# Conditioned token mixing, quantised low-rank gated FFN, convolution and fp8 FFN

A Trainium2 kernel in raw Bass, and a series of changes to it. Each change is traced through the code, then its result is given.

Each engine runs its own instruction stream, and named semaphores order every hand-over between them. For each of four 512-token tiles, `condition(t)` multiplies `x_nat` by the block-diagonal `mix` into four PSUM banks; the vector engine's `split_mixed` adds the bias row, and high and low parts are kept for the float32r matmuls. Quantised gate, up and down products with low-rank corrections follow, and the result is added back into `x_nat`. Each 128-token group is then split into the two planes of `stage`, stored to the DRAM tensor `turned`, reloaded into one of four `xt` buffers and convolved. A last feed-forward layer rounds activations and weights to the fp8 grid and writes through a ring of four output buffers.

## The inputs

The reference program's inputs, by name, type and shape:

~~~text
x: float32 [64, 32, 512]
cond_128: float32 [64, 128]
fside_S_0: float32 [32]
L0_cond_W0: float32 [128, 128]
L0_cond_b0: float32 [128]
L0_cond_W1: float32 [128, 128]
L0_cond_b1: float32 [128]
L0_cond_W2: float32 [128, 8]
L0_cond_b2: float32 [8]
L0_cond_weight: float32 [8, 32, 32, 1]
L0_cond_bias_k: float32 [8, 32]
L0_ffn_gate_q: int32 [1376, 512]
L0_ffn_gate_scale: float32 [1376]
L0_ffn_gate_A: float32 [512, 32]
L0_ffn_gate_B: float32 [32, 1376]
L0_ffn_up_q: int32 [1376, 512]
L0_ffn_up_scale: float32 [1376]
L0_ffn_up_A: float32 [512, 32]
L0_ffn_up_B: float32 [32, 1376]
L0_ffn_down_q: int32 [512, 1376]
L0_ffn_down_scale: float32 [512]
L0_ffn_down_A: float32 [1376, 32]
L0_ffn_down_B: float32 [32, 512]
L1_cond_weight: float32 [32, 8, 9]
L1_cond_c_weight: float32 [32, 128]
L1_ffn_weight: float32 [512, 512]
~~~

## The kernel

This version passes the check below. Parts that the changes do not touch are left out, as marked.

~~~python
from contextlib import ExitStack
from concourse import mybir
F32 = mybir.dt.float32
F32R = mybir.dt.float32r
BF16 = mybir.dt.bfloat16
I32 = mybir.dt.int32
ACT = mybir.ActivationFunctionType
ALU = mybir.AluOpType
AX_X = mybir.AxisListType.X
P = 128
B, S, H = 64, 32, 512
TOKENS = B * S
I = 1376
R = 32
EXPERTS = 8
TAPS, PAD = 9, 4
CONV_GROUPS = 4
Q_ZERO, Q_STEP, LR_SCALE = 7.5, 0.005, 0.02
FP8_MAX, AMAX_MIN = 448.0, 1e-12
HC = H // P
IC = -(-I // P)
GROUPS = TOKENS // P
GB = P // S
TILE = 512
TILES = TOKENS // TILE
TG = TILE // P
PHASES = H // P
SHIFTS = 3
Q = 2 * GB
CG = S // CONV_GROUPS
STEPS = (1,) + (2,) * (GROUPS // 2 - 1) + (1,)
RING = 8
OUTS = 4
WARM = (4, 2, 1, 6, 1, 2)
LRC = R * I // P
MIX_BANK, BIAS_BANK = 5, 4
FIRST_BANK = (6, 3, 7, MIX_BANK)
EARLY = 6
XT = 4
CONV_AFTER = (3, 3, 2, 8)
CONV_FROM = tuple(sum(CONV_AFTER[:j]) for j in range(TG))
XMAX, WMAX = PHASES * GROUPS, PHASES * GROUPS + 2
W_SPREAD = 5
W_EACH = 3
W_STEPS = 4
ROUND_SCALE, ROUND_MIN = 2.0 ** 20, 1.5 * 2.0 ** 14
COND_WIDTHS = (B, P, P, EXPERTS, 1, 1, EXPERTS)
COND_AT = tuple(sum(COND_WIDTHS[:n]) for n in range(len(COND_WIDTHS)))
COND_COLS = sum(COND_WIDTHS)
OB = P // S
def width(ic):
    return min(P, I - ic * P)
def build(nc, x, cond_pack, cond_w, bias_k, gate_q, up_q, gate_s, up_s,
          lr_a, lr_b, down_q, down_s, down_a, down_b, conv_w, ctx_w, fside, ffn_w,
          batch_mask, ident_in, sel_in, turned, bias_row, lr_b_rows, out):
    with ExitStack() as ctx:
        def sb(name, shape, dt, stack=ctx):
            return stack.enter_context(nc.sbuf_tensor(name, shape, dt))
        def sem(name):
            return ctx.enter_context(nc.semaphore(name))
        ps = ctx.enter_context(nc.psum_tensor("ps", [P, 8, 512], F32))
        x_nat = sb("x_nat", [P, GROUPS, H], F32)
        conv_wt = sb("conv_wt", [P, SHIFTS, 2, P], F32R)
        ctx_rhs = sb("ctx_rhs", [P, GB, S], F32R)
        ctx_pick = sb("ctx_pick", [P, GROUPS], F32R)
        stage = sb("stage", [P, 2, H], F32R)
        diag = sb("diag", [P, P], F32)
        ident = sb("ident", [P, P], F32)
# ... lines 69 to 142 left out
        conv_part = b_buf
        ffn_f = mix[:].rearrange("p g q -> p (g q)")
        ffn_q = agg_b[:, 0:TOKENS // 2].bitcast(BF16)
        w_abs16 = agg_b[:, TOKENS // 2:TOKENS // 2 + H // 2].bitcast(BF16)
# ... lines 147 to 161 left out
        const_set = sem("const_set")
        mix_zero = sem("mix_zero")
        h0_mm, h0_act = sem("h0_mm"), sem("h0_act")
        h1_mm, h1_act = sem("h1_mm"), sem("h1_act")
        logit_mm = sem("logit_mm")
        soft = sem("soft")
        exp_done = sem("exp_done")
        att_tr = sem("att_tr")
        att_ready = sem("att_ready")
        mix_mm = sem("mix_mm")
        mix_ready, mix_saved, mix_rest = sem("mix_ready"), sem("mix_saved"), sem("mix_rest")
        aggb_mm, aggb_ready = sem("aggb_mm"), sem("aggb_ready")
        row_mm, row_ready, row_stored, row_in = sem("row_mm"), sem("row_ready"), sem("row_stored"), sem("row_in")
        ctx_mm, ctx_sum, ctx_full = sem("ctx_mm"), sem("ctx_sum"), sem("ctx_full")
        ctx_hi, ctx_ready = sem("ctx_hi"), sem("ctx_ready")
        q_ready = sem("q_ready")
        scale_ready = sem("scale_ready")
        lra_hi, lra_ready = sem("lra_hi"), sem("lra_ready")
        lrb_hi, lrb_ready = sem("lrb_hi"), sem("lrb_ready")
        down_hi, down_ready = sem("down_hi"), sem("down_ready")
        conv_hi, conv_ready = sem("conv_hi"), sem("conv_ready")
        cond_mm = sem("cond_mm")
        xs_ready = sem("xs_ready")
        x1_hi_ready, x1_lo_ready = sem("x1_hi_ready"), sem("x1_lo_ready")
        p_mm, p_hi_ready, p_lo_ready = sem("p_mm"), sem("p_hi_ready"), sem("p_lo_ready")
        sel_mm, t4_hi_ready, t4_lo_ready = sem("sel_mm"), sem("t4_hi_ready"), sem("t4_lo_ready")
        q_mm, l_mm = sem("q_mm"), sem("l_mm")
        ag_ready, au_ready = sem("ag_ready"), sem("au_ready")
        g_ready, u_ready = sem("g_ready"), sem("u_ready")
        silu_ready, h_ready = sem("silu_ready"), sem("h_ready")
        h_hi_ready, h_lo_ready = sem("h_hi_ready"), sem("h_lo_ready")
        down_mm = sem("down_mm")
        pd_mm, pd_hi_ready, pd_lo_ready = sem("pd_mm"), sem("pd_hi_ready"), sem("pd_lo_ready")
        seld_mm = sem("seld_mm")
        t4d_hi_ready, t4d_lo_ready = sem("t4d_hi_ready"), sem("t4d_lo_ready")
        down_l_mm = sem("down_l_mm")
        yq_ready, y_ready, x2_ready = sem("yq_ready"), sem("y_ready"), sem("x2_ready")
        stage_hi_ready, stage_lo_ready = sem("stage_hi_ready"), sem("stage_lo_ready")
        stored = sem("stored")
        xt_in = [sem(f"xt_in{n}") for n in range(XT)]
        xt_zero = sem("xt_zero")
        conv_mm, part_out, z_ready = sem("conv_mm"), sem("part_out"), sem("z_ready")
        amax_ready = sem("amax_ready")
# ... lines 205 to 213 left out
        ffn_mm, o_act, o_dve = sem("ffn_mm"), sem("o_act"), sem("o_dve")
        slots = [("gate", ic) if m == 0 else ("up", ic) for ic in range(IC) for m in range(2)]
        slots += [("down", ic) for ic in range(IC)]
        def slot_width(n):
            kind, ic = slots[n]
            return H if kind == "down" else HC * width(ic)
        def slot(n):
            return x_nat[:, GROUPS - RING + n % RING, 0:slot_width(n)].bitcast(I32)
        def slot_dram(n):
            kind, ic = slots[n]
            a = {"gate": gate_q, "up": up_q, "down": down_q}[kind]
            return a[:, H * ic:H * ic + slot_width(n)]
        def slot_weights(n):
            kind, ic = slots[n]
            w = {"gate": gate_w[:], "up": up_w[:], "down": down_w[:].rearrange("p c n -> p (c n)")}[kind]
            return w[:, H * ic:H * ic + slot_width(n)]
        def bank(ic, n):
            return 4 * (ic % 2) + n
# ... lines 232 to 236 left out
        def by_chunk(ap, k):
            return ap[:, 0:k * H].rearrange("p (c q) -> p c q", c=HC)
        def conv_out(g, part):
            banks = ps[:, 2 * (g % 2):2 * (g % 2) + 2, :].rearrange("p k (b m n) -> p (k b) m n", b=2, m=2)
            return banks[:, :, part, :]
        def fused(g):
            return g % 4 != 3
        def evicted_before(g, by_act):
            return sum(fused(e) == by_act for e in range(g))
        def wait_evicted(engine, g):
            if fused(g):
                engine.wait_ge(o_act, evicted_before(g + 1, True))
            else:
                engine.wait_ge(o_dve, evicted_before(g + 1, False))
        def wait_o_free(engine, n, g):
            if n >= OUTS and g == steps[n][0]:
                engine.wait_ge(out_done[n % OUTS], 16 * (n // OUTS))
        def o_rows(n, g):
            j = g - steps[n][0]
            return o_buf[:, n % OUTS, j * H:(j + 1) * H]
        def plain(ap):
            return ap.bitcast(F32)
        def x_tile(dram, t):
            return dram[t * TILE:(t + 1) * TILE, :].rearrange("(g p) h -> p g h", p=P)
        def mix_cells(src, q, b, g0, g1):
            cells = src[q * S:(q + 1) * S, :].rearrange("p (o g b) -> p b g o", g=GROUPS, b=GB)[:, b, g0:g1]
            blocks = mix[b * S:(b + 1) * S, g0:g1, b * S:(b + 1) * S].rearrange("p g (o q) -> p q g o", q=OB)[:, q]
            return blocks, cells
# ... lines 265 to 268 left out
        def _(sp):
# ... lines 270 to 274 left out
            def load_slot(n):
                if n >= RING:
                    sp.wait_ge(q_ready, n - RING + 1)
                sp.dma_start(slot(n), slot_dram(n)).then_inc(q_in[n % RING], 16)
            sp.dma_start(stage_lr_b[:].rearrange("p m n -> p (m n)"), lr_b).then_inc(lrb_in, 16)
            load_slot(0)
            sp.dma_start(x_nat[:, 0:TG, :], x_tile(x, 0)).then_inc(x_in[0], 16)
            for n in range(1, 4):
                load_slot(n)
# ... lines 284 to 287 left out
            sp.dma_start(lr_b_rows.rearrange("m v r (c n) -> (r c) m v n", n=LRC),
                         plain(lr_b_parts[:])).then_inc(lrb_stored, 16)
            for n in range(4, 6):
                load_slot(n)
# ... lines 292 to 300 left out
            sp.dma_start(stage_down_b[:], down_b).then_inc(down_in, 16)
            sp.dma_start(stage_conv[:].rearrange("p s n -> p (s n)"), conv_w).then_inc(conv_in, 16)
            sp.dma_start(stage_mask[:], batch_mask).then_inc(conv_in, 16)
            sp.dma_start(stage_side[:], fside).then_inc(conv_in, 16)
            sp.dma_start(stage_ctx_w[:], ctx_w).then_inc(conv_in, 16)
            for n in range(RING, 2 * IC):
                load_slot(n)
            sp.dma_start(x_nat[:, TG:2 * TG, :], x_tile(x, 1)).then_inc(x_in[1], 16)
            for n in range(2 * IC, 3 * IC):
                load_slot(n)
            sp.wait_ge(q_ready, 3 * IC)
            for t in range(2, TILES):
                sp.dma_start(x_nat[:, t * TG:(t + 1) * TG, :], x_tile(x, t)).then_inc(x_in[t], 16)
            def store(g):
                sp.wait_ge(stage_hi_ready, g + 1)
                sp.wait_ge(stage_lo_ready, g + 1)
                sp.dma_start(turned[g].rearrange("m p h -> p m h"), plain(stage[:])).then_inc(stored, 16)
            def load(g):
                sp.wait_ge(stored, 16 * (g + 1))
                if g < XT:
                    sp.wait_ge(q_mm, 2 * TILES * IC)
                    sp.wait_ge(xt_zero, XT)
                else:
                    sp.wait_ge(conv_mm, g - XT + 1)
                sp.dma_start(plain(xt[g % XT][:, :, 1:P + 1]),
                             turned[g].rearrange("m (b c) (k n) -> (c k) (m b) n", b=GB, n=P)
                             ).then_inc(xt_in[g % XT], 16)
            for g in range((TILES - 1) * TG):
                if g == (TILES - 1) * TG - 1:
                    sp.wait_ge(cond_mm, TILES * HC)
                    sp.dma_start(ffn_f, ffn_w).then_inc(ffn_in, 16)
                store(g)
# ... lines 333 to 350 left out
        def _(pe):
            mm = nc.tensor.matmul
            def keep_clock(n):
                for _ in range(n):
                    mm(ps[:, 7, :], warm_ones[:, 0:P], warm_ones[:], start=True, stop=True)
            pe.wait_ge(const_set, 2)
            keep_clock(WARM[0])
            pe.wait_ge(cond_in, 16)
            mm(ps[:, 0, 0:B], w0_sb, cond_sb, start=True, stop=True).then_inc(h0_mm, 1)
            keep_clock(WARM[1])
            pe.wait_ge(h0_act, 1)
            mm(ps[:, 1, 0:B], w1_sb, h0[:], start=True, stop=True).then_inc(h1_mm, 1)
            keep_clock(WARM[2])
            pe.wait_ge(h1_act, 1)
            mm(ps[0:B, 2, 0:EXPERTS], h1[:], w2_sb, start=True, stop=True).then_inc(logit_mm, 1)
            keep_clock(WARM[3])
            pe.wait_ge(soft, 4)
            pe.wait_ge(lr_in, 2 * 16)
            nc.tensor.transpose(ps[0:EXPERTS, 3, 0:B], att[:], ident[0:B, 0:B]).then_inc(att_tr, 1)
            pe.wait_ge(att_ready, 1)
            pe.wait_ge(mixw_in, 2 * 16)
            for o in range(S // OB):
                last = mm(ps[:, MIX_BANK, o * B:(o + 1) * B], cond_w_sb[:, o, :], att_t[:], start=True, stop=True)
            last.then_inc(mix_mm, 1)
            keep_clock(WARM[4])
            pe.wait_ge(att_ready, 2)
            mm(ps[:, BIAS_BANK, :], ones[0:EXPERTS, :], att_bias[:].rearrange("k b s -> k (b s)"),
               start=True, stop=True).then_inc(aggb_mm, 1)
            mm(ps[0:B, 2, 0:S], att_t[:], bias_k_sb[:], start=True, stop=True).then_inc(row_mm, 1)
            def condition(t):
                pe.wait_ge(x_in[t], 16)
                for c in range(HC):
                    to = FIRST_BANK[c] if t == 0 else c
                    if to == MIX_BANK:
                        pe.wait_ge(mix_saved, 1)
                    for g in range(t * TG, (t + 1) * TG):
                        last = mm(ps[:, to, (g % TG) * P:(g % TG + 1) * P], x_nat[:, g, c * P:(c + 1) * P],
                                  mix[:, g, :], start=True, stop=True)
                    last.then_inc(cond_mm, 1)
            def down_repeat(t):
                pe.wait_ge(pd_hi_ready, t + 1)
                pe.wait_ge(pd_lo_ready, t + 1)
                mm(ps[:, 7, :], sel[:], pd[:], start=True, stop=True).then_inc(seld_mm, 1)
            def down_low_rank(t, j):
                if j == 0:
                    pe.wait_ge(t4d_hi_ready, t + 1)
                    pe.wait_ge(t4d_lo_ready, t + 1)
                mm(ps[:, 6 + j % 2, :], t4d[:, j * P:(j + 1) * P], down_b4[:],
                   start=True, stop=True).then_inc(down_l_mm, 1)
            def down(t, j):
                if j == 0:
                    pe.wait_ge(u_ready, t * IC + IC - 1)
                    if t == 0:
                        pe.wait_ge(down_ready, 1)
                if j >= 2:
                    pe.wait_ge(y_ready, t * TG + j - 1)
                for ic in range(IC):
                    k = width(ic)
                    if j == 0:
                        pe.wait_ge(h_lo_ready, t * IC + ic + 1)
# ... lines 411 to 416 left out
                    for part in (h_hi, h_lo):
                        first, end = ic == 0 and part is h_hi, ic == IC - 1 and part is h_lo
                        if j == 0:
                            low = mm(ps[0:2 * R, 6, :], down_a_w[0:k, ic].rearrange("p m r -> p (m r)"),
                                     part[0:k, ic, :], start=first, stop=end)
                        last = mm(ps[:, 4 + j % 2, :], part[0:k, ic, j * P:(j + 1) * P], down_w[0:k, ic, :],
                                  start=first, stop=end)
                if j == 0:
                    low.then_inc(pd_mm, 1)
                last.then_inc(down_mm, 1)
                if j > 0:
                    down_low_rank(t, j)
            def quantised_chunk(t, ic, m, c):
                if t == 0 and c == 0:
                    pe.wait_ge(q_ready, 2 * ic + m + 1)
                w = (gate_w, up_w)[m]
                k = width(ic)
                for part in (x1_hi, x1_lo):
                    last = mm(ps[0:k, bank(ic, 2 * m), :], w[:, H * ic + c * k:H * ic + (c + 1) * k],
                              part[:, c, :], start=c == 0 and part is x1_hi, stop=c == HC - 1 and part is x1_lo)
                if c == HC - 1:
                    last.then_inc(q_mm, 1)
            def quantised(t, ic, m):
                for c in range(HC):
                    quantised_chunk(t, ic, m, c)
            def low_rank(t, ic, m):
                mm(ps[0:width(ic), bank(ic, 2 * m + 1), :], lr_b4[:, m, ic * P:ic * P + width(ic)], t4[m],
                   start=True, stop=True).then_inc(l_mm, 1)
            def spread(diagonal, to, mm_sem):
                pe.wait_ge(diagonal, 1)
                mm(ps[:, to, 0:P], ones[:], diag[:], start=True, stop=True).then_inc(mm_sem, 1)
            def convolve(g):
                pe.wait_ge(xt_in[g % XT], 16 * (g // XT + 1))
                if g == 0:
                    pe.wait_ge(conv_ready, 1)
                    pe.wait_ge(ctx_ready, 2)
                    pe.wait_ge(u_ready, TILES * IC)
                if g >= 2:
                    pe.wait_ge(z_ready, g - 1)
                for b in range(GB):
# ... lines 457 to 462 left out
                    if b % 2 == 1:
                        last = mm(bank_out[:, :, 0:P].rearrange("p b (f o) -> p b f o", f=PHASES),
                                  ctx_pick[:, g:g + 1].to_broadcast([P, P]),
                                  ctx_rhs[:, b - 1:b + 1].unsqueeze(2).to_broadcast([P, 2, PHASES, S]),
                                  start=False, stop=True)
                last.then_inc(conv_mm, 1)
            keep_clock(WARM[5])
            pe.wait_ge(mix_ready, 2)
            condition(0)
            def context():
                pe.wait_ge(conv_in, 4 * 16)
                for m in range(2):
                    last = mm(ps[m * B:(m + 1) * B, 3, 0:S], cond_sb, stage_ctx_w[:], start=True, stop=True)
                last.then_inc(ctx_mm, 1)
            for t in range(TILES):
                if t == 0:
# ... lines 479 to 481 left out
                for c in range(HC):
# ... lines 483 to 488 left out
                    if c == HC - 1:
                        last.then_inc(p_mm, 1)
                    if t == 0:
                        quantised_chunk(0, 0, 0, c)
# ... lines 493 to 504 left out
                for m in range(2):
                    mm(ps[:, bank(1, 2 * m + 1), :], sel[:], pa[m], start=True, stop=True).then_inc(sel_mm, 1)
                if t == 0:
                    pe.wait_ge(ag_ready, 1)
# ... lines 509 to 541 left out
            def add_input(g):
                if g >= 8:
                    wait_evicted(pe, g - 8)
                mm(ps[:, g % 8, :], diag[:], x_nat[:, g, :], start=True, stop=False)
# ... lines 546 to 549 left out
            for n, (g0, k) in enumerate(steps):
                pe.wait_ge(q_fp8_ready, n + 1)
                for g in range(g0, g0 + k):
                    if not fused(g) and g >= 8:
                        wait_evicted(pe, g - 8)
                    for c in range(HC):
                        last = mm(ps[:, g % 8, :], by_chunk(q_fp8[:, n % 2], k)[:, c, (g - g0) * P:(g - g0 + 1) * P],
                                  ffn_q[:, c * H:(c + 1) * H], start=c == 0 and not fused(g), stop=c == HC - 1)
                    last.then_inc(ffn_mm, 1)
                for g in range(g0 + k, min(g0 + k + 2, GROUPS)):
                    if n + 1 < len(steps) and g < steps[n + 1][0] + steps[n + 1][1] and fused(g):
                        add_input(g)
        @block.scalar
        def _(act):
            copy, activation = ACT.Copy, nc.scalar.activation
            def load_table(n, func):
                activation(stat[:, 3 + n:4 + n], ones[0:B, 0:1], func)
# ... lines 567 to 583 left out
            for q in range(2, OB):
                for b in range(GB):
                    last = activation(*mix_cells(ps[:, MIX_BANK, :], q, b, 0, TG), copy)
            last.then_inc(mix_ready, 1)
            def split_high(t, c):
                act.wait_ge(xs_ready, t * HC + c + 1)
                activation(x1_hi[:, c, :], split_buf[c], copy).then_inc(x1_hi_ready, 1)
            def split_mixed(t):
                for c in range(HC):
                    split_high(t, c)
            def x_a_high(t):
                act.wait_ge(p_mm, t + 1)
                for m, rows in enumerate(high_rows):
                    activation(pa[m][rows], ps[rows, bank(0, 1), :], copy, scale=LR_SCALE).then_inc(p_hi_ready, 1)
            act.wait_ge(aggb_mm, 1)
            activation(agg_b[:, 0:TILE], ps[:, BIAS_BANK, :], copy).then_inc(aggb_ready, 1)
            act.wait_ge(mix_ready, 2)
            activation(mix_kept, ps[:, MIX_BANK, :], copy).then_inc(mix_saved, 1)
            split_mixed(0)
            act.wait_ge(sel_w_in, 16)
            activation(sel[:], stage_sel[:], copy)
            x_a_high(0)
            def spread_rest(q):
                act.wait_ge(mix_saved, 1)
                for b in range(GB):
                    activation(*mix_cells(mix_kept, q, b, TG, GROUPS), copy).then_inc(mix_rest, 1)
            def down_weights_high():
                act.wait_ge(down_in, 3 * 16)
                activation(down_a_w[:, :, 0, :], stage_down_a[:], copy).then_inc(down_hi, 1)
                activation(down_b4[:], stage_down_b[:], copy).then_inc(down_hi, 1)
            def repeated_high(t):
                for m in range(2):
                    act.wait_ge(sel_mm, 2 * t + m + 1)
                    activation(t4[m], ps[:, bank(1, 2 * m + 1), :], copy).then_inc(t4_hi_ready, 1)
            def convolution_high():
                act.wait_ge(conv_in, 4 * 16)
                activation(conv_wt[:, :, 0, :], stage_conv[:], copy).then_inc(conv_hi, 1)
                activation(ctx_pick[:], stage_mask[:, GB:], copy).then_inc(ctx_ready, 1)
                act.wait_ge(ctx_full, 1)
                activation(ctx_rhs[:].rearrange("p b o -> p (b o)"), y_buf[:, 1, 0:P], copy).then_inc(ctx_hi, 1)
            def down_parts_high(t):
                act.wait_ge(pd_mm, t + 1)
                activation(pd[0:2 * R, :], ps[0:2 * R, 6, :], copy, scale=LR_SCALE).then_inc(pd_hi_ready, 1)
            def down_high(t):
                act.wait_ge(seld_mm, t + 1)
                activation(t4d[:], ps[:, 7, :], copy).then_inc(t4d_hi_ready, 1)
            def h_high(t, ic):
                n = t * IC + ic
                act.wait_ge(h_ready, n + 1)
                k = width(ic)
                activation(h_hi[0:k, ic, :], a_buf[0:k, ic % 2, :], copy).then_inc(h_hi_ready, 1)
            def stage_high(g):
                act.wait_ge(x2_ready, g + 1)
                if g > 0:
                    act.wait_ge(stored, 16 * g)
                activation(stage[:, 0, :], x_nat[:, g, :], copy).then_inc(stage_hi_ready, 1)
            def conv_low(g):
                act.wait_ge(conv_mm, g + 1)
                if g == 0:
                    act.wait_ge(h_ready, TILES * IC)
                if g >= 2:
                    act.wait_ge(z_ready, g - 1)
                activation(conv_part[:, g % 2, :].rearrange("p (b n) -> p b n", b=GB), conv_out(g, 1),
                           copy).then_inc(part_out, 1)
# ... lines 648 to 704 left out
            def magnitude(n, g, k):
                if n >= 2:
                    act.wait_ge(m_ready, n - 1)
                activation(by_chunk(v16[:, n % 2], k), t_t[:, :, g * P:(g + k) * P], ACT.Abs,
                           scale=x_round).then_inc(v_ready, 1)
            def evict(n, g0, k):
                for g in range(g0, g0 + k):
                    wait_o_free(act, n, g)
                    if fused(g):
                        act.wait_ge(ffn_mm, g + 1)
                        activation(o_rows(n, g), ps[:, g % 8, :], copy, scale=out_scale).then_inc(o_act, 1)
            act.wait_ge(x_scale_ready, 1)
            for n, step in enumerate(steps):
                if n == 4:
                    act.wait_ge(x_scale_ready, 4)
                if n >= 4:
                    evict(n - 4, *steps[n - 4])
                magnitude(n, *step)
            for n in range(len(steps) - 4, len(steps)):
                evict(n, *steps[n])
        @block.gpsimd
        def _(pool):
            nc.gpsimd.memset(mix[:], 0.0).then_inc(mix_zero, 1)
            pool.wait_ge(row_ready, 1)
            nc.gpsimd.dma_start(bias_row, row_sb).then_inc(row_stored, 16)
            pool.wait_ge(row_stored, 16)
            nc.gpsimd.dma_start(agg_b[:, TILE:], bias_row.rearrange("b o -> (b o)")[TILE:].partition_broadcast(P)
                                ).then_inc(row_in, 16)
            def stage_low(g):
                pool.wait_ge(stage_hi_ready, g + 1)
                nc.gpsimd.tensor_tensor(stage[:, 1, :], x_nat[:, g, :], plain(stage[:, 0, :]),
                                        ALU.subtract).then_inc(stage_lo_ready, 1)
            for t in range(TILES):
                for ic in range(IC):
                    n = t * IC + ic
                    k = width(ic)
                    pool.wait_ge(h_hi_ready, n + 1)
                    nc.gpsimd.tensor_tensor(h_lo[0:k, ic, :], a_buf[0:k, ic % 2, :], plain(h_hi[0:k, ic, :]),
                                            ALU.subtract).then_inc(h_lo_ready, 1)
                    if ic == 3 and t > 0:
                        stage_low(t * TG - 1)
                for j in range(TG if t + 1 < TILES else TG - 1):
                    n = t * TG + j
                    pool.wait_ge(y_ready, n + 1)
                    nc.gpsimd.tensor_tensor(x_nat[:, n, :], y_buf[:, j % 2, :], x_nat[:, n, :],
                                            ALU.add).then_inc(x2_ready, 1)
                    if j < TG - 1:
                        stage_low(n)
        @block.vector
        def _(dve):
            v = nc.vector
            v.memset(ones[:], 1.0).then_inc(const_set, 1)
            v.memset(warm_ones[:], 1.0).then_inc(const_set, 1)
            dve.wait_ge(cond_in, 16)
            dve.wait_ge(logit_mm, 1)
            v.tensor_tensor(logits[:], ps[0:B, 2, 0:EXPERTS], b2_sb, ALU.add).then_inc(soft, 1)
            dve.wait_ge(soft, 1)
            v.tensor_reduce(stat[:, 0:1], logits[:], AX_X, ALU.max, negate=True).then_inc(soft, 1)
            dve.wait_ge(exp_done, 1)
            v.reciprocal(stat[:, 2:3], stat[:, 1:2]).then_inc(soft, 1)
            dve.wait_ge(soft, 3)
            v.tensor_scalar(att[:], probs[:], stat[:, 2:3], None, ALU.mult).then_inc(soft, 1)
            dve.wait_ge(att_tr, 1)
            v.tensor_copy(att_t[:], ps[0:EXPERTS, 3, 0:B]).then_inc(att_ready, 1)
            dve.wait_ge(att_ready, 1)
            dve.wait_ge(mixw_in, 2 * 16)
            first = TILE // S
            v.tensor_tensor(att_bias[:], att_t[:, 0:first].unsqueeze(2).to_broadcast([EXPERTS, first, S]),
                            bias_k_sb[:].unsqueeze(1).to_broadcast([EXPERTS, first, S]),
                            ALU.mult).then_inc(att_ready, 1)
            dve.wait_ge(lra_hi, 1)
            v.tensor_tensor(lr_a_w[:, :, :, 1, :], stage_lr_a[:], plain(lr_a_w[:, :, :, 0, :]),
                            ALU.subtract).then_inc(lra_ready, 1)
            dve.wait_ge(lrb_hi, 1)
            v.tensor_tensor(lr_b_parts[:, :, 1, :], stage_lr_b[:], plain(lr_b_parts[:, :, 0, :]),
                            ALU.subtract).then_inc(lrb_ready, 1)
            dve.wait_ge(mix_mm, 1)
            dve.wait_ge(mix_zero, 1)
            for q in range(2):
                for b in range(GB):
                    last = v.tensor_copy(*mix_cells(ps[:, MIX_BANK, :], q, b, 0, TG))
            last.then_inc(mix_ready, 1)
            def convert(n):
                dve.wait_ge(q_in[n % RING], 16 * (n // RING + 1))
                v.tensor_scalar(slot_weights(n), slot(n), Q_ZERO, None, ALU.subtract).then_inc(q_ready, 1)
            def split_mixed(t):
                for c in range(HC):
                    dve.wait_ge(cond_mm, t * HC + c + 1)
                    v.tensor_tensor(split_buf[c], ps[:, FIRST_BANK[c] if t == 0 else c, :], agg_b[:, t * TILE:(t + 1) * TILE],
                                    ALU.add).then_inc(xs_ready, 1)
                    if c == 0 and t == 0:
                        convert(2)
                    if c > 0:
                        split_low(t, c - 1)
                split_low(t, HC - 1)
            def split_low(t, c):
                dve.wait_ge(x1_hi_ready, t * HC + c + 1)
                v.tensor_tensor(x1_lo[:, c, :], split_buf[c], plain(x1_hi[:, c, :]),
                                ALU.subtract).then_inc(x1_lo_ready, 1)
            def x_a_low(t):
                for m in range(2):
                    dve.wait_ge(p_hi_ready, 2 * t + m + 1)
                    v.scalar_tensor_tensor(pa[m][low_rows[m]], ps[high_rows[m], bank(0, 1), :], LR_SCALE,
                                           plain(pa[m][high_rows[m]]), ALU.mult, ALU.subtract).then_inc(p_lo_ready, 1)
            dve.wait_ge(row_mm, 1)
            v.tensor_copy(row_sb, ps[0:B, 2, 0:S]).then_inc(row_ready, 1)
            convert(0)
            convert(1)
            dve.wait_ge(aggb_ready, 1)
# ... lines 814 to 819 left out
            x_a_low(0)
            dve.wait_ge(conv_in, 4 * 16)
            dve.wait_ge(ctx_mm, 1)
            v.tensor_tensor(y_buf[:, 0, 0:S], ps[:, 3, 0:S], stage_side[:], ALU.add).then_inc(ctx_sum, 1)
            dve.wait_ge(ctx_sum, 1)
            v.tensor_tensor(y_buf[:, 1, 0:P].rearrange("p (b o) -> p b o", b=GB),
                            y_buf[:, 0, 0:S].unsqueeze(1).to_broadcast([P, GB, S]),
                            stage_mask[:, 0:GB].unsqueeze(2).to_broadcast([P, GB, S]), ALU.mult).then_inc(ctx_full, 1)
            def down_a_low():
                dve.wait_ge(down_hi, 1)
                v.tensor_tensor(down_a_w[:, :, 1, :], stage_down_a[:], plain(down_a_w[:, :, 0, :]), ALU.subtract)
                dve.wait_ge(down_in, 3 * 16)
                v.tensor_scalar(down_sb[:], down_sb[:], Q_STEP, None, ALU.mult)
            def down_b_low():
                dve.wait_ge(down_hi, 2)
                for q in (1, 3):
                    rows = slice(q * S, (q + 1) * S)
                    last = v.tensor_tensor(down_b4[rows, :], stage_down_b[rows, :], plain(down_b4[rows, :]),
                                           ALU.subtract)
                last.then_inc(down_ready, 1)
            def convolution_low():
                dve.wait_ge(conv_hi, 1)
                v.tensor_tensor(conv_wt[:, :, 1, :], stage_conv[:], plain(conv_wt[:, :, 0, :]),
                                ALU.subtract).then_inc(conv_ready, 1)
                dve.wait_ge(ctx_hi, 1)
                low = ctx_rhs[B:P].rearrange("p b o -> p (b o)")
                v.tensor_tensor(low, y_buf[B:P, 1, 0:P], plain(low), ALU.subtract).then_inc(ctx_ready, 1)
            def down_scaled(t, j):
                n = t * TG + j
                dve.wait_ge(down_mm, n + 1)
                if n >= 2:
                    dve.wait_ge(x2_ready, n - 1)
                v.tensor_tensor(y_buf[:, j % 2, :], ps[:, 4 + j % 2, :], down_sb[:], ALU.mult).then_inc(yq_ready, 1)
            def down_parts_low(t):
                dve.wait_ge(pd_hi_ready, t + 1)
                v.scalar_tensor_tensor(pd[2 * R:P, :], ps[0:2 * R, 6, :], LR_SCALE, plain(pd[0:2 * R, :]), ALU.mult,
                                       ALU.subtract).then_inc(pd_lo_ready, 1)
            def down_low(t):
                dve.wait_ge(t4d_hi_ready, t + 1)
                v.tensor_tensor(t4d[64:P, :], ps[64:P, 7, :], plain(t4d[64:P, :]), ALU.subtract).then_inc(
                    t4d_lo_ready, 1)
            def down_sum(t, j):
                n = t * TG + j
                dve.wait_ge(down_l_mm, n + 1)
                dve.wait_ge(yq_ready, n + 1)
                v.tensor_tensor(y_buf[:, j % 2, :], ps[:, 6 + j % 2, :], y_buf[:, j % 2, :],
                                ALU.add).then_inc(y_ready, 1)
            def diagonal(col, largest, done):
                dve.wait_ge(largest, 1)
                v.tensor_scalar(diag[:], ident[:], amax[:, col:col + 1], None, ALU.mult).then_inc(done, 1)
            def scale_from(row_mm, at, largest, inverse, steps_done):
                dve.wait_ge(row_mm, 1)
                v.tensor_reduce(largest, ps[:, at, 0:P], AX_X, ALU.max).then_inc(steps_done, 1)
                dve.wait_ge(steps_done, 1)
                v.tensor_scalar(largest, largest, AMAX_MIN, None, ALU.max).then_inc(steps_done, 1)
                dve.wait_ge(steps_done, 2)
                v.reciprocal(inverse, largest).then_inc(steps_done, 1)
                dve.wait_ge(steps_done, 3)
            def weight_max(c):
                dve.wait_ge(ffn_in, 16)
                v.tensor_reduce(amax[:, WMAX + c:WMAX + c + 1], ffn_f[:, c * H:(c + 1) * H], AX_X, ALU.max,
                                apply_absolute_value=True).then_inc(wmax_part, 1)
            def weight_largest():
                dve.wait_ge(wmax_part, HC)
                v.tensor_reduce(amax[:, XMAX + 1:XMAX + 2], amax[:, WMAX:WMAX + HC], AX_X, ALU.max).then_inc(wmax, 1)
                diagonal(XMAX + 1, wmax, w_diag)
            def weight_scale():
                scale_from(w_row_mm, bank(W_SPREAD, 1), w_max, w_inv, w_steps)
                v.tensor_scalar(w_scale, w_inv, FP8_MAX, None, ALU.mult).then_inc(w_steps, 1)
                v.tensor_scalar(w_round, w_inv, FP8_MAX, ROUND_SCALE, ALU.mult,
                                ALU.mult).then_inc(w_steps, 1)
                dve.wait_ge(w_steps, 5)
            def round_weight(n):
# ... lines 893 to 901 left out
                elif n % W_STEPS == 2:
                    v.tensor_tensor(w_m16, w_plus, w_m16, ALU.subtract).then_inc(wq_step, 1)
                else:
                    v.tensor_scalar(ffn_q[:, c * H:(c + 1) * H], w_m16, FP8_MAX, -FP8_MAX, ALU.min,
                                    ALU.max).then_inc(wq_step, 1)
            def conv_sum(g):
                dve.wait_ge(part_out, g + 1)
                if g == 0:
                    dve.wait_ge(q_mm, 2 * TILES * IC)
                v.tensor_tensor(t_t[:, :, g * P:(g + 1) * P].rearrange("p f (b o) -> p b f o", b=GB),
                                conv_out(g, 0).rearrange("p b (f o) -> p b f o", f=PHASES),
                                conv_part[:, g % 2, :].rearrange("p (b f o) -> p b f o", b=GB, f=PHASES),
                                ALU.add).then_inc(z_ready, 1)
                dve.wait_ge(z_ready, g + 1)
                v.tensor_reduce(amax[:, PHASES * g:PHASES * (g + 1)], t_t[:, :, g * P:(g + 1) * P], AX_X, ALU.max,
                                apply_absolute_value=True).then_inc(amax_ready, 1)
            for t in range(TILES):
                if t > 0:
                    x_a_low(t)
                for m in range(2):
                    dve.wait_ge(t4_hi_ready, 2 * t + m + 1)
                    v.tensor_tensor(t4[m][64:P], ps[64:P, bank(1, 2 * m + 1), :], plain(t4[m][64:P]),
                                    ALU.subtract).then_inc(t4_lo_ready, 1)
                for ic in range(IC):
                    n = t * IC + ic
# ... lines 927 to 961 left out
                if t == TILES - 1:
                    dve.wait_ge(q_mm, 2 * TILES * IC)
                    for n in range(XT):
                        for at in (0, P + 1):
                            last = v.memset(plain(xt[n][:, :, at:at + 1]), 0.0)
                        last.then_inc(xt_zero, 1)
                down_parts_low(t)
                for j in range(TG):
# ... lines 970 to 984 left out
            dve.wait_ge(y_ready, n + 1)
            v.tensor_tensor(x_nat[:, n, :], y_buf[:, n % 2, :], x_nat[:, n, :], ALU.add).then_inc(x2_ready, 1)
            dve.wait_ge(stage_hi_ready, n + 1)
            v.tensor_tensor(stage[:, 1, :], x_nat[:, n, :], plain(stage[:, 0, :]),
                            ALU.subtract).then_inc(stage_lo_ready, 1)
            for g in range(CONV_FROM[-1], GROUPS):
                conv_sum(g)
# ... lines 992 to 1006 left out
            def round_from(n, g, k):
                dve.wait_ge(v_ready, n + 1)
                if n >= 2:
                    dve.wait_ge(q_fp8_ready, n - 1)
                v.tensor_scalar(m16[:, n % 2, 0:k * H], v16[:, n % 2, 0:k * H], ROUND_MIN, None,
                                ALU.max).then_inc(m_ready, 1)
            def add_round(n, g, k):
                dve.wait_ge(m_ready, n + 1)
                v.scalar_tensor_tensor(by_chunk(v_plus[:, n % 2], k), t_t[:, :, g * P:(g + k) * P], x_scale,
                                       by_chunk(m16[:, n % 2], k), ALU.mult, ALU.add).then_inc(v_plus_ready, 1)
            def subtract(n, g, k):
                dve.wait_ge(v_plus_ready, n + 1)
                if n >= 2:
                    dve.wait_ge(ffn_mm, steps[n - 1][0])
                v.tensor_tensor(q_fp8[:, n % 2, 0:k * H], v_plus[:, n % 2, 0:k * H], m16[:, n % 2, 0:k * H],
                                ALU.subtract).then_inc(q_fp8_ready, 1)
            def output(n, g0, k):
                for g in range(g0, g0 + k):
                    wait_o_free(dve, n, g)
                    if not fused(g):
                        dve.wait_ge(ffn_mm, g + 1)
                        v.scalar_tensor_tensor(o_rows(n, g), ps[:, g % 8, :], out_scale, x_nat[:, g, :],
                                               ALU.mult, ALU.add).then_inc(o_dve, 1)
# ... lines 1030 to 1039 left out
def kernel(x, cond_128, fside_S_0, L0_cond_W0, L0_cond_b0, L0_cond_W1, L0_cond_b1, L0_cond_W2, L0_cond_b2,
# ... lines 1041 to 1048 left out
    def chunked(w):
        w = a(w).T[order].reshape(HC, P, I)
        return np.concatenate([w[:, :, ic * P:ic * P + width(ic)].transpose(1, 0, 2).reshape(P, -1)
                               for ic in range(IC)], axis=1)
    def by_chunk(w):
        w = a(w)
        w = np.concatenate([w, np.zeros((IC * P - I,) + w.shape[1:], w.dtype)])
        return w.reshape(IC, P, -1).transpose(1, 0, 2).reshape(P, -1)
    def broadcast(w, n):
        return np.broadcast_to(a(w)[None, :], (n, len(w)))
# ... lines 1059 to 1077 left out
    arrays = {
# ... lines 1079 to 1085 left out
        "down_a": by_chunk(L0_ffn_down_A), "down_b": np.tile(a(L0_ffn_down_B)[:, order], (4, 1)),
# ... lines 1087 to 1093 left out
    aps = [nc.dram_tensor(k, v.shape, mybir.dt.from_np(v.dtype), kind="ExternalInput").ap()
           for k, v in arrays.items()]
    out = nc.dram_tensor("out", (TOKENS, H), F32, kind="ExternalOutput").ap()
    turned = nc.dram_tensor("turned", (GROUPS, 2, P, H), F32, kind="Internal").ap()
    bias_row = nc.dram_tensor("bias_row", (B, S), F32, kind="Internal").ap()
    lr_b_rows = nc.dram_tensor("lr_b_rows", (2, 2, R, I), F32, kind="Internal").ap()
# ... lines 1100 to 1105 left out
~~~

## The check

Each version is built for the chip and then run in the instruction-level simulator with its race detector on. The run must end, and the outputs must be finite and agree with the reference within bounds. A version can fail by a data race (a PSUM bank conflict among them), a semaphore race, a deadlock, NaN or inf, wrong values, a read of memory that it has not written, or a refusal by the build. The simulator fills memory that was never written with NaN and refuses most reads of bytes that still belong to an earlier tile.

## Change 1, to the kernel above

~~~diff
--- before.py
+++ after.py
@@ -18,6 +18,7 @@
 Q_ZERO, Q_STEP, LR_SCALE = 7.5, 0.005, 0.02
 FP8_MAX, AMAX_MIN = 448.0, 1e-12
 HC = H // P
+HALF = P // 2
 IC = -(-I // P)
 GROUPS = TOKENS // P
 GB = P // S
@@ -379,14 +380,19 @@
             mm(ps[0:B, 2, 0:S], att_t[:], bias_k_sb[:], start=True, stop=True).then_inc(row_mm, 1)
             def condition(t):
                 pe.wait_ge(x_in[t], 16)
-                for c in range(HC):
-                    to = FIRST_BANK[c] if t == 0 else c
-                    if to == MIX_BANK:
+                for phase in range(4):
+                    if t == 0 and phase == 1:
                         pe.wait_ge(mix_saved, 1)
                     for g in range(t * TG, (t + 1) * TG):
-                        last = mm(ps[:, to, (g % TG) * P:(g % TG + 1) * P], x_nat[:, g, c * P:(c + 1) * P],
-                                  mix[:, g, :], start=True, stop=True)
-                    last.then_inc(cond_mm, 1)
+                        for half in range(2):
+                            c = 2 * (phase % 2) + (half + phase // 2) % 2
+                            to = FIRST_BANK[c] if t == 0 else c
+                            rows = slice(half * HALF, (half + 1) * HALF)
+                            at = (g % TG) * P + half * HALF
+                            last = mm(ps[:, to, at:at + HALF], x_nat[rows, g, c * P:(c + 1) * P],
+                                      mix[rows, g, rows], start=True, stop=True)
+                            if phase >= 2 and g == (t + 1) * TG - 1:
+                                last.then_inc(cond_mm, 1)
             def down_repeat(t):
                 pe.wait_ge(pd_hi_ready, t + 1)
                 pe.wait_ge(pd_lo_ready, t + 1)
~~~

The change splits each matmul in `condition` into two 64-row, 64-column halves, issued over four phases that pair different `c` per half, with `cond_mm` incremented in the last two phases. Two things are to be checked: whether writes from the two row halves into one bank of `ps` never overlap in time, and whether each `cond_mm` count awaited in `split_mixed` implies that bank `c` is complete.

With `c = 2 * (phase % 2) + (half + phase // 2) % 2`, phase 0 sends half 0 to `c` = 0 and half 1 to `c` = 1, and phase 2 swaps them. At `t == 0`, `FIRST_BANK` puts `c` = 1 in bank 3. The last matmul of phase 0 (g = 3, rows 64–127) writes columns 448–511 there; the first of phase 2 (g = 0, rows 0–63) writes columns 0–63, both over all 128 partitions. Between them stand eight phase 1 matmuls and `pe.wait_ge(mix_saved, 1)`, which follows the scalar engine's copy of the mix bank and covers no matmul of `condition`. The Trainium skill's PSUM page leaves it to software to synchronise two row tiles that write one bank. No semaphore does so here, so the two writes race.

`cond_mm` holds a second fault. Its first increment belongs to half 0 of phase 2, which is `c` = 1, yet `split_mixed` reads bank 6 for `c` = 0 at count 1. This is met later, because phase 2's first matmul is issued before either increment.

Verdict: it fails with a data race.

Result: the version failed with a data race.

~~~text
PsumBankConflict: PSUM bank conflict (core 0): PE WRITE(ps) and the earlier PE WRITE(ps) both use PSUM bank 3, partitions 0-31, and nothing orders them: the earlier instruction is PE instruction #38 and engine PE is only synchronized with PE instructions through #27. PSUM collision: two Tensor Engine matmuls from different row tiles (stationary operands at SBUF partitions 64 and 0, tiling mode 64x128) write the same PSUM bank quadrant (partitions 0-127 and 0-127) without ordering. The PE array runs different row tiles of one tiling mode concurrently; on trn2 this is NRT error 1004 (PSUM_COLLISION) at 4 or more fp32 columns per matmul and silently wrong sums at 1-2 columns. Order the two with a semaphore wait, or put them on different banks. (neuron-cc's scheduler fences such pairs, in a pass concourse does not run; Tile serializes the accesses to each PSUM bank.)
[cut]
~~~

## Change 2, to the kernel above

~~~diff
--- before.py
+++ after.py
@@ -18,6 +18,7 @@
 Q_ZERO, Q_STEP, LR_SCALE = 7.5, 0.005, 0.02
 FP8_MAX, AMAX_MIN = 448.0, 1e-12
 HC = H // P
+HALF = P // 2
 IC = -(-I // P)
 GROUPS = TOKENS // P
 GB = P // S
@@ -180,7 +181,7 @@
         lrb_hi, lrb_ready = sem("lrb_hi"), sem("lrb_ready")
         down_hi, down_ready = sem("down_hi"), sem("down_ready")
         conv_hi, conv_ready = sem("conv_hi"), sem("conv_ready")
-        cond_mm = sem("cond_mm")
+        half_mm, cond_mm = [sem(f"half_mm{n}") for n in range(2)], sem("cond_mm")
         xs_ready = sem("xs_ready")
         x1_hi_ready, x1_lo_ready = sem("x1_hi_ready"), sem("x1_lo_ready")
         p_mm, p_hi_ready, p_lo_ready = sem("p_mm"), sem("p_hi_ready"), sem("p_lo_ready")
@@ -379,14 +380,21 @@
             mm(ps[0:B, 2, 0:S], att_t[:], bias_k_sb[:], start=True, stop=True).then_inc(row_mm, 1)
             def condition(t):
                 pe.wait_ge(x_in[t], 16)
-                for c in range(HC):
-                    to = FIRST_BANK[c] if t == 0 else c
-                    if to == MIX_BANK:
+                for phase in range(4):
+                    if t == 0 and phase == 1:
                         pe.wait_ge(mix_saved, 1)
+                    if phase >= 2:
+                        pe.wait_ge(half_mm[phase % 2], 2 * (t + 1))
                     for g in range(t * TG, (t + 1) * TG):
-                        last = mm(ps[:, to, (g % TG) * P:(g % TG + 1) * P], x_nat[:, g, c * P:(c + 1) * P],
-                                  mix[:, g, :], start=True, stop=True)
-                    last.then_inc(cond_mm, 1)
+                        for half in range(2):
+                            c = 2 * (phase % 2) + (half + phase // 2) % 2
+                            to = FIRST_BANK[c] if t == 0 else c
+                            rows = slice(half * HALF, (half + 1) * HALF)
+                            at = (g % TG) * P + half * HALF
+                            last = mm(ps[:, to, at:at + HALF], x_nat[rows, g, c * P:(c + 1) * P],
+                                      mix[rows, g, rows], start=True, stop=True)
+                            if g == (t + 1) * TG - 1:
+                                last.then_inc(half_mm[phase] if phase < 2 else cond_mm, 1)
             def down_repeat(t):
                 pe.wait_ge(pd_hi_ready, t + 1)
                 pe.wait_ge(pd_lo_ready, t + 1)
~~~

The change splits the matmuls of `condition` into 64-row halves over four phases, with new `half_mm` semaphores counted in the first two phases and awaited in the last two. Two things are to be checked: whether the `cond_mm` count that `split_mixed` awaits for `c` covers both halves of that bank, and whether the `half_mm` waits order the two row halves' writes to each bank of `ps`.

Per tile `cond_mm` rises four times, on the g = `(t + 1) * TG - 1` matmuls of phases 2 and 3. In phase 2, half 0 carries `c` = 1 and half 1 carries `c` = 0, so the first increment belongs to `c` = 1 and the second to `c` = 0. `split_mixed` still runs `dve.wait_ge(cond_mm, t * HC + c + 1)`. At t = 0 and `c` = 0 that is count 1, after which the vector engine reads all 512 columns of bank 6. The half 1 matmul that writes columns 448–511 of bank 6 raises the count to 2, and the read does not wait for it. By the Trainium skill's PSUM page, a matmul write and a vector read in one bank and quadrant collide. `c` = 2 has the same gap at count 3.

Each of `half_mm[0]` and `half_mm[1]` rises by 2 per tile, once per half, and phases 2 and 3 wait for `2 * (t + 1)`. The swapped row halves are therefore apart. The read of bank 6 remains a race.

Verdict: it fails with a data race.

Result: the version failed with a data race.

~~~text
PsumBankConflict: PSUM bank conflict (core 0): DVE READ(ps) and the earlier PE WRITE(ps) both use PSUM bank 6, partitions 0-31, and nothing orders them: the earlier instruction is PE instruction #54 and engine DVE is only synchronized with PE instructions through #53. Two engines may not access one 2048-byte PSUM bank within the same 32-partition quadrant at the same time, reads included and whether or not their bytes overlap (here partitions 0-127 on PE and 0-127 on DVE): the bank is one single-ported RAM per partition and the hardware does not arbitrate. On trn2 the NEFF runs to completion and NRT reports TRAINIUM_NC_ERROR_TYPE_PSUM_COLLISION (NRT_EXEC_COMPLETED_WITH_ERR, code 1004), a colliding read can return corrupted data and a colliding Activation or DVE write is mostly dropped; measured for every pairing of a PE write, an Activation read or write and a DVE read or write in one block, clean across quadrants and across banks. Order the two with a semaphore wait, or put them on different banks. (neuron-cc's scheduler fences such pairs, in a pass concourse does not run; Tile serializes the accesses to each PSUM bank.)
[cut]
~~~

## Change 3, to the kernel above

~~~diff
--- before.py
+++ after.py
@@ -18,6 +18,7 @@
 Q_ZERO, Q_STEP, LR_SCALE = 7.5, 0.005, 0.02
 FP8_MAX, AMAX_MIN = 448.0, 1e-12
 HC = H // P
+HALF = P // 2
 IC = -(-I // P)
 GROUPS = TOKENS // P
 GB = P // S
@@ -180,7 +181,7 @@
         lrb_hi, lrb_ready = sem("lrb_hi"), sem("lrb_ready")
         down_hi, down_ready = sem("down_hi"), sem("down_ready")
         conv_hi, conv_ready = sem("conv_hi"), sem("conv_ready")
-        cond_mm = sem("cond_mm")
+        half_mm, cond_mm = [sem(f"half_mm{n}") for n in range(2)], sem("cond_mm")
         xs_ready = sem("xs_ready")
         x1_hi_ready, x1_lo_ready = sem("x1_hi_ready"), sem("x1_lo_ready")
         p_mm, p_hi_ready, p_lo_ready = sem("p_mm"), sem("p_hi_ready"), sem("p_lo_ready")
@@ -379,14 +380,21 @@
             mm(ps[0:B, 2, 0:S], att_t[:], bias_k_sb[:], start=True, stop=True).then_inc(row_mm, 1)
             def condition(t):
                 pe.wait_ge(x_in[t], 16)
-                for c in range(HC):
-                    to = FIRST_BANK[c] if t == 0 else c
-                    if to == MIX_BANK:
+                for phase in range(4):
+                    if t == 0 and phase == 1:
                         pe.wait_ge(mix_saved, 1)
+                    if phase >= 2:
+                        pe.wait_ge(half_mm[phase % 2], 2 * (t + 1))
                     for g in range(t * TG, (t + 1) * TG):
-                        last = mm(ps[:, to, (g % TG) * P:(g % TG + 1) * P], x_nat[:, g, c * P:(c + 1) * P],
-                                  mix[:, g, :], start=True, stop=True)
-                    last.then_inc(cond_mm, 1)
+                        for half in range(2):
+                            c = 2 * (phase % 2) + (half + phase // 2) % 2
+                            to = FIRST_BANK[c] if t == 0 else c
+                            rows = slice(half * HALF, (half + 1) * HALF)
+                            at = (g % TG) * P + half * HALF
+                            last = mm(ps[:, to, at:at + HALF], x_nat[rows, g, c * P:(c + 1) * P],
+                                      mix[rows, g, rows], start=True, stop=True)
+                            if g == (t + 1) * TG - 1:
+                                last.then_inc(half_mm[phase] if phase < 2 else cond_mm, 1)
             def down_repeat(t):
                 pe.wait_ge(pd_hi_ready, t + 1)
                 pe.wait_ge(pd_lo_ready, t + 1)
@@ -789,7 +797,7 @@
                 v.tensor_scalar(slot_weights(n), slot(n), Q_ZERO, None, ALU.subtract).then_inc(q_ready, 1)
             def split_mixed(t):
                 for c in range(HC):
-                    dve.wait_ge(cond_mm, t * HC + c + 1)
+                    dve.wait_ge(cond_mm, t * HC + c // 2 * 2 + 2)
                     v.tensor_tensor(split_buf[c], ps[:, FIRST_BANK[c] if t == 0 else c, :], agg_b[:, t * TILE:(t + 1) * TILE],
                                     ALU.add).then_inc(xs_ready, 1)
                     if c == 0 and t == 0:
~~~

The change splits the matmuls of `condition` into 64-row halves over four phases ordered by `half_mm`, and makes `split_mixed` wait for `cond_mm` in steps of two. Two things are to be checked: whether the `half_mm` waits keep the two row halves' writes to one bank of `ps` apart, and whether the `cond_mm` count awaited for `c` covers both halves of its bank.

Phase 0 sends half 0 to `c` = 0 and half 1 to `c` = 1; phase 1 does the same for 2 and 3; phases 2 and 3 swap the halves. Within a phase the halves write different banks. `half_mm[0]` rises twice per tile, on the last matmul of each half in phase 0, and phase 2 waits for `2 * (t + 1)`. `half_mm[1]` does the same for phases 1 and 3. The Trainium skill's PSUM page states that matmuls complete in program order, so the earlier groups are covered and within a tile the row halves never meet in one bank. Between one tile's `condition` and the next stand that tile's products, which read `x1_hi` for all four `c`; the last of these is made only after `split_mixed` has seen `cond_mm` at `t * HC + 4`. At t = 0 `condition` first writes bank 5 in phase 1, after `mix_saved`.

`cond_mm` gets two increments in phase 2 and two in phase 3, four per tile. `split_mixed` waits for `t * HC + 2` at `c` = 0 and 1, and `t * HC + 4` at `c` = 2 and 3. Count 2 means both swapped halves of the first pair are written, and phase 0 ended before them; count 4 says the same of the second pair. `mix` is zero outside its 32 by 32 diagonal blocks, so 64-row halves lose no term.

Verdict: it passes the check.

Result: the version passed the check.

## Change 4, on top of change 3

~~~diff
--- before.py
+++ after.py
@@ -393,8 +393,8 @@
                             at = (g % TG) * P + half * HALF
                             last = mm(ps[:, to, at:at + HALF], x_nat[rows, g, c * P:(c + 1) * P],
                                       mix[rows, g, rows], start=True, stop=True)
-                            if g == (t + 1) * TG - 1:
-                                last.then_inc(half_mm[phase] if phase < 2 else cond_mm, 1)
+                            if phase >= 2 and g == (t + 1) * TG - 1:
+                                last.then_inc(cond_mm, 1)
             def down_repeat(t):
                 pe.wait_ge(pd_hi_ready, t + 1)
                 pe.wait_ge(pd_lo_ready, t + 1)
~~~

The change restricts the semaphore increment in `condition` to phases 2 and 3, where it goes to `cond_mm`, and leaves the waits as they are. Two things are to be checked: whether `cond_mm` still rises by `HC` per tile as `split_mixed` expects, and whether each `half_mm` semaphore reaches `2 * (t + 1)` for the waits ahead of phases 2 and 3.

The increment now reads `if phase >= 2 and g == (t + 1) * TG - 1:` with `last.then_inc(cond_mm, 1)`. Two halves in each of phases 2 and 3 give four increments per tile, which equals `HC`. The counts that `split_mixed` awaits, `t * HC + 2` and `t * HC + 4`, would be right if those phases ran.

The version it starts from introduced `half_mm` with one increment, `last.then_inc(half_mm[phase] if phase < 2 else cond_mm, 1)`, worth 2 per tile on each of the two semaphores. That line is replaced, so both stay at 0. `pe.wait_ge(half_mm[phase % 2], 2 * (t + 1))` still stands ahead of phase 2, and at t = 0 it needs `half_mm[0]` at 2. The tensor engine stops there with 0 of 2, and `cond_mm` stays at 0. The vector engine's `split_mixed` needs 2 before it adds into `split_buf[0]`, so `xs_ready` stays at 0. The scalar engine's `split_high(0, 0)` needs `xs_ready` at 1, and gpsimd needs `h_hi_ready` at 1 from the scalar engine. No engine can proceed.

Verdict: it deadlocks.

Result: the version deadlocked.

~~~text
DeadlockException: Deadlock detected!
simulate(): machine quiescent with 71 timeline(s) still parked — deadlock:
  core 0 I-2572: parked on SemWait { wait: SyncWait { sync_type: semaphore, id: 166, ant_name: Some("xs_ready"), wait_mode: sem_ge_imm, wait_value: Some(1), wait_reg: None }, receive_overhead_ns: 8 }
  core 0 I-2574: parked on DeviceAcquire { device: Engine { engine: Activation, component: WAIT_STAGE }, role: OTHER, parts: DeviceParts { mask: 65535, mode: 0 } }
  core 0 I-2576: parked on DeviceAcquire { device: Engine { engine: Activation, component: WAIT_STAGE }, role: OTHER, parts: DeviceParts { mask: 65535, mode: 0 } }
  core 0 I-2578: parked on DeviceAcquire { device: Engine { engine: Activation, component: WAIT_STAGE }, role: OTHER, parts: DeviceParts { mask: 65535, mode: 0 } }
[cut]
~~~
